# A change to a kernel

A Trainium2 kernel in raw Bass. Each change is traced through the code before it is run; then its result is given, and at the end why.

## The inputs

From the reference program:

~~~python
kernel_name = 'mk_adaln_d1_jaxref_r8_b4f02f'
~~~

The reference program's inputs, by name, type and shape:

~~~text
L0_attn_hidden_states: float32 [1, 2048, 256]
L0_attn_Wq: float32 [256, 2048]
L0_attn_bq: float32 [2048]
L0_attn_Wc: float32 [256, 1]
L0_attn_bc: float32 [1]
L0_attn_Wk: float32 [256, 128]
L0_attn_bk: float32 [128]
L0_attn_Wv: float32 [256, 128]
L0_attn_bv: float32 [128]
L0_attn_Wlk: float32 [256, 2048]
L0_attn_blk: float32 [2048]
L0_attn_Wlv: float32 [256, 2048]
L0_attn_blv: float32 [2048]
L0_attn_qn_w: float32 [128]
L0_attn_kn_w: float32 [128]
L0_attn_sink_k: float32 [16, 128]
L0_attn_sink_v: float32 [16, 128]
L0_attn_Wo: float32 [2048, 256]
L0_attn_bo: float32 [256]
L0_ffn_router_w: float32 [16, 256]
L0_ffn_w_gate: float32 [16, 256, 176]
L0_ffn_w_up: float32 [16, 256, 176]
L0_ffn_w_down: float32 [16, 176, 256]
L0_ffn_sh_gate: float32 [256, 704]
L0_ffn_sh_up: float32 [256, 704]
L0_ffn_sh_down: float32 [704, 256]
L0_ffn_sh_gate_w: float32 [256, 1]
L0_c: float32 [1, 256]
L0_wmod: float32 [256, 1536]
~~~

## The kernel

This version passes the check below. Parts that the changes do not touch are left out, as marked.

~~~python
from contextlib import ExitStack
import numpy as np
import concourse.bass as bass
from concourse import mybir
P = 128
S = 2048
HID = 256
KH = HID // P
NH = 16
HD = 128
NT = S // P
HG = 4
NG = NH // HG
NU = NG * NT
GW = HG * HD
R = 16
C = S // R
WIN = 128
ROPE = HD // 2
HALF = ROPE // 2
EPS_RMS = 1e-6
EPS_LN = 1e-5
MASKED = -1e30
# ... lines 24 to 26 left out
I_SH = 704
EG = E + 1
PADK = TOPK
TG = 512
NTG = S // TG
TPG = TG // P
BIAS_ROW = NH
NSH = -(-I_SH // P)
SHW = NSH * P
SH_COLS = 2 * KH * SHW + NSH * HID
EX_COLS = 2 * KH * I_MOE + KH * HID
NPREX = 8
EX_LOW = 2 * KH * I_MOE + HID
# ... lines 40 to 44 left out
NY = 4
# ... lines 46 to 52 stand in the diff
WCH = WCOLS // NT
# ... lines 54 to 61 left out
def bc(ap, dim, n):
    ap = ap.unsqueeze(dim)
    shape = list(ap.shape)
    shape[dim] = n
    return ap.to_broadcast(shape)
def build(nc, d):
    with ExitStack() as ctx:
        def sb(name, shape, dt=F32, stack=ctx):
            return stack.enter_context(nc.sbuf_tensor(name, shape, dt))
        def sem(name, stack=ctx):
            return stack.enter_context(nc.semaphore(name))
        psum = ctx.enter_context(nc.psum_tensor("psum", [P, 8, 512], F32))
        ident = sb("ident", [P, P])
        gates = sb("gates", [P, 2, HID])
        x_acc = sb("x_acc", [P, NT, HID])
# ... lines 77 to 83 stand in the diff
        ln_rstd = sb("ln_rstd", [P, NT])
# ... lines 85 to 89 left out
        def moments(chain, half):
            dv = nc.vector
            at = slice(half * NT // 2, (half + 1) * NT // 2)
            me, m2e, mo, m2o = (stats[:, at, c] for c in (1, 2, 4, 5))
            a, b, v = (ln_tmp[:, c, at] for c in range(3))
            dv.tensor_tensor(b, me, mo, ALU.subtract)
            chain(dv.tensor_tensor(a, me, mo, ALU.add))
            dv.tensor_scalar(ln_mean[:, at], a, 0.5, None, ALU.mult)
            chain(dv.tensor_tensor(b, b, b, ALU.mult))
            dv.tensor_tensor(a, m2e, m2o, ALU.add)
            chain(dv.tensor_scalar(b, b, 0.25, EPS_LN, ALU.mult, ALU.add))
            return dv.scalar_tensor_tensor(v, a, 1.0 / HID, b, ALU.mult, ALU.add)
        def rstd_half(half):
            at = slice(half * NT // 2, (half + 1) * NT // 2)
            return nc.gpsimd.tensor_tensor(ln_rstd[:, at], ln_tmp[:, 2, at], half_const[:, 0:NT // 2], ALU.pow)
# ... lines 105 to 111 left out
        def chain_on(eng, s):
            n = [0]
            def link(ins):
                n[0] += 1
                ins.then_inc(s, 1)
                eng.wait_ge(s, n[0])
            return link
        att = ctx.enter_context(ExitStack())
        base = [-(-nc.sbuf_base // 32) * 32]
        where = {}
        def over(name, off, shape, dt=F32):
            return nc.alloc_sbuf_tensor_at(name, shape, dt, offset=off)
        def put(name, shape, dt=F32):
            where[name] = base[0]
            t = over(name, base[0], shape, dt)
            base[0] += -(-int(np.prod(shape[1:])) * (2 if dt == BF16 else 4) // 32) * 32
            return t
        hT = put("hT", [P, KH, S])
        w_split = put("w_split", [P, 2, 2, WCOLS], F32R)
        w_out = put("w_out", [P, 2, 2, HG * HID], F32R)
# ... lines 132 to 136 left out
        cv_split = put("cv_split", [P, 2, HD], F32R)
# ... lines 138 to 140 left out
        prob = put("prob", [P, HG, LW])
        probT = put("probT", [P, 2, HG, P])
        probT_ent = put("probT_ent", [P, 2, HG, P], F32R)
# ... lines 144 to 147 left out
        squares = put("squares", [P, HG, HD])
# ... lines 149 to 156 left out
        sums = put("sums", [P, 2, HG])
# ... lines 158 to 164 stand in the diff
        assert base[0] <= 229344, base[0]
        w_first = over("w_first", where["w_split"] + 8 * WCOLS, [P, WCOLS])[:]
# ... lines 167 to 174 stand in the diff
        rows = over("rows", where["bias_qk"] + 8 * GW + 4 * NH * P, [P, 4, HD])[:]
# ... lines 176 to 190 left out
        def little(name, shape):
            t = over(name, small[0], shape)
            small[0] += -(-int(np.prod(shape[1:])) * 4 // 32) * 32
            return t[:]
        cv = little("cv", [P, HD])
        ck_r = little("ck_r", [P, 4, HALF])
        trig_c = little("trig_c", [P, 2, HALF])
        sink_kT = little("sink_kT", [P, NH])
        b_c = little("b_c", [P, 1])
# ... lines 200 to 207 stand in the diff
        lg_c = little("lg_c", [P, 1])
        nmr = little("nmr", [P, NT // 2])
        pool_t = little("pool_t", [P, 3, C // NT])
# ... lines 211 to 222 stand in the diff
            "out_low mod_out sink_high sink_low pre_done keys_low dve_step").split())
        wmod_in = [sem(f"wmod_in{n}", pre) for n in range(3)]
        x_in = [sem(f"x_in{n}", pre) for n in range(2)]
        un = ctx.enter_context(ExitStack())
# ... lines 227 to 233 stand in the diff
        t_order = (2, 0, 1)
        NPRE = NU - NT
        def tile_of(u):
            return u & (NT - 1)
        def group_of(u):
# ... lines 239 to 248 stand in the diff
            return u & 1
# ... lines 250 to 254 left out
        with nc.Block() as block:
            @block.sync
            def _(sp):
# ... lines 258 to 260 left out
                    sp.dma_start(o_stage[:], d["w_out"][group_of(e + NT), tile_of(e), :, :]).then_inc(s["o_staged"], 16)
                def load(to, name, s_in, src=None):
                    sp.dma_start(to, d[name] if src is None else src).then_inc(s_in, 16)
# ... lines 264 to 281 left out
                load(trig_c, "trig_c", kv_in)
# ... lines 283 to 290 stand in the diff
                for e in range(1, 3):
                    sp.wait_ge(s["w_low"], e)
# ... lines 293 to 296 left out
                for b in range(1, NACC):
                    sp.dma_start(acc[b].rearrange("(t p) n -> p t n", p=P), bc(pads[:, 0:HID], 1, NT + 1)).then_inc(filled, 16)
# ... lines 299 to 304 stand in the diff
                    if e < 3 + NG - 1:
# ... lines 306 to 312 left out
                sp.wait_ge(s["qk_biased"], NPRE)
                for g in range(NG):
# ... lines 315 to 320 stand in the diff
            def _(pe):
# ... lines 322 to 369 left out
                def turn_probs(u, parts, nxt2=True):
# ... lines 371 to 374 left out
                        pe.wait_ge(s["prob_own"], u + 1)
# ... lines 376 to 396 stand in the diff
                    for c in range(2):
                        pe.wait_ge(s["p_ready"], 3 * u + 2 + c)
# ... lines 399 to 511 left out
                pe.wait_ge(identb_in, 16)
# ... lines 513 to 519 stand in the diff
            @block.scalar
            def _(act):
# ... lines 522 to 546 left out
                def exps(u):
                    act.wait_ge(s["rstd_kept"], u + 1)
                    act.wait_ge(s["nmax_ready"], u + 1)
                    for c, (lo, hi) in enumerate(((0, 2 * P), (LC - 1, LC + width(u)))):
                        for h in range(HG):
                            to = c * shift(u)
                            ins = a.activation(prob[:, h, lo + to:hi + to], psum[:, SC_BANK + h, lo:hi], ACT.Exp, bias=nmx[:, c, h:h + 1],
                                               scale=rstd_q[:, h:h + 1], accum_out=sums[:, c, h:h + 1])
# ... lines 555 to 560 left out
                def keep_rstd(u):
                    act.wait_ge(s["rstd_ready"], 2 * u + 2)
                    a.copy(rstd_q[:], rstd[:, 1, :]).then_inc(s["rstd_kept"], 1)
                def probs_evac(u, parts=range(3)):
# ... lines 565 to 573 stand in the diff
# ... lines 574 to 636 left out
# ... lines 637 to 643 stand in the diff
# ... lines 644 to 669 left out
# ... lines 670 to 681 stand in the diff
                normalise(NU - 1)
# ... lines 683 to 685 left out
            def _(dve):
# ... lines 687 to 711 left out
                def maxima(u):
# ... lines 713 to 723 left out
                    v.scalar_tensor_tensor(nmx[:], mx[:], -1.0, bc(rstd_q[:], 1, 2), ALU.mult, ALU.mult).then_inc(s["nmax_ready"], 1)
# ... lines 725 to 736 stand in the diff
                                        ALU.mult).then_inc(s["ent_prob"], 1)
                    else:
# ... lines 739 to 745 stand in the diff
                    v.tensor_tensor(keys[:, 1, :, at], psum[:, K_BANK, :].rearrange("p (h t) -> p h t", h=HG), keys[:, 0, :, at].bitcast(F32),
                                    ALU.subtract).then_inc(s["k_ready"], 1)
# ... lines 748 to 763 left out
                def low_out(e):
                    dve.wait_ge(s["o_high"], e + 1)
                    at = bass.ds(tile_of(e) * OCH, OCH)
                    slot = group_of(e + NT) & 1
# ... lines 768 to 776 stand in the diff
                                    ctxT[:, 0, :, :].rearrange("p h t -> p (h t)").bitcast(F32), ALU.subtract).then_inc(s["ctx_low"], 1)
                def low_h(u):
                    dve.wait_ge(s["h_high"], u + 1)
                    v.tensor_tensor(h_now[:, 1, :, :], hT[:, :, bass.ds(tile_of(u) * P, P)], h_now[:, 0, :, :].bitcast(F32),
                                    ALU.subtract).then_inc(s["h_split"], 1)
# ... lines 782 to 788 stand in the diff
                    if prev:
# ... lines 790 to 794 left out
                    if nxt:
# ... lines 796 to 802 stand in the diff
# ... lines 803 to 814 left out
                    if nxt:
# ... lines 816 to 825 stand in the diff
                    v.tensor_copy(sv_bias[:, :, BIAS_ROW], blvT)
# ... lines 827 to 838 stand in the diff
                link(v.tensor_tensor(c_tmp[:, 1, :], cT, c_tmp[:, 2, :], ALU.mult))
                v.tensor_copy(c_rep, bc(c_tmp[:, 1, :], 2, P)).then_inc(c_spread, 1)
                def statistics(half):
                    dve.wait_ge(x_in[half], 16)
                    for i in range(half * NT // 2, (half + 1) * NT // 2):
                        v.bn_stats(stats[:, i, :], x_acc[:, i, :]).then_inc(stats_done, 1)
                    dve.wait_ge(stats_done, (half + 1) * NT // 2)
                    moments(link, half).then_inc(var_done, 1)
# ... lines 847 to 928 left out
                x1, x2 = ck[:, 0, 0:HALF], ck[:, 0, HALF:ROPE]
# ... lines 930 to 935 left out
                v.tensor_tensor(ck[:, 1, HALF:ROPE], ck_r[:, 2, :], ck_r[:, 3, :], ALU.add)
# ... lines 937 to 945 stand in the diff
# ... lines 946 to 952 left out
                inverses(NU - 1)
# ... lines 954 to 959 stand in the diff
            def _(pool):
# ... lines 961 to 976 left out
                def step(u, prev=True, nxt=True, nxt2=True, weights=True, outs=True):
                    if prev:
                        normalise(u - 1)
# ... lines 980 to 985 stand in the diff
                g.memset(sink_prob[:], 1.0).then_inc(zeroed, 1)
                pool.wait_ge(pool_const, 1)
# ... lines 988 to 995 left out
# ... lines 996 to 1001 stand in the diff
        att.close()
        with ExitStack() as ff:
            base = -(-nc.sbuf_base // 32) * 32
# ... lines 1005 to 1008 left out
            w_sh = at("w_sh", H2 + 32768, [P, 2, SH_COLS], F32R)
# ... lines 1010 to 1034 left out
            so = [0]
            def scratch(name, shape, dt=F32):
                size = int(np.prod(shape[1:])) * (2 if dt == BF16 else 4)
                t = at(name, so[0], shape, dt)
                so[0] += -(-size // 32) * 32
# ... lines 1040 to 1046 stand in the diff
            rep = scratch("rep", [P, NT, E + PADK])
# ... lines 1048 to 1068 left out
            ltri = consts[:, E:E + E * E].rearrange("p (a b) -> p a b", a=E)
# ... lines 1070 to 1076 stand in the diff
                     "y_done w_ready y_ready added0 added1 added2 fin_half fin_ready r_step pads_set")
# ... lines 1078 to 1089 left out
            def split_shared(eng, e, j):
                eng.wait_ge(f["sh_high"], 1)
                for lo, parts, width in ((j * P, 2 * KH, P), (2 * KH * SHW + j * HID, 1, HID)):
                    def cols(t):
                        if parts == 1:
                            return t[:, lo:lo + width]
                        return t[:, 0:parts * SHW].rearrange("p (c n) -> p c n", c=parts)[:, :, lo:lo + width]
                    ins = e.tensor_tensor(cols(w_sh[:, 1, :]), cols(sh_raw[:]), cols(w_sh[:, 0, :]).bitcast(F32), ALU.subtract)
                return ins
            def wait_added(eng, t):
                eng.wait_ge(f[f"added{t % NACC}"], 16 * (t // NACC + 1))
            with nc.Block() as block:
# ... lines 1102 to 1108 stand in the diff
                        sp.dma_start(stage[:, e % 2, :], d["w_ex"][e]).then_inc(f[f"ex_in{e % 2}"], 16)
# ... lines 1110 to 1149 left out
                    sp.wait_ge(f["out_stored"], 16 * NTG)
# ... lines 1151 to 1166 stand in the diff
                            ins = product(psum[0:EG, n, :], [w_rt_split[:, part, k * EG:(k + 1) * EG] for part in range(2)],
# ... lines 1168 to 1190 left out
# ... lines 1191 to 1200 stand in the diff
                        for m, bank, done in ((0, G_BANK, "gate_done"), (1, U_BANK, "up_done")):
# ... lines 1202 to 1290 left out
                    down_r(NTILE - 1)
# ... lines 1292 to 1303 stand in the diff
                        bank = 4 + 2 * (n % 2)
# ... lines 1305 to 1372 left out
                @block.gpsimd
# ... lines 1374 to 1383 stand in the diff
                    pool.wait_ge(f["idx_ready"], 1)
# ... lines 1385 to 1400 left out
# ... lines 1401 to 1427 stand in the diff
                            i = n * TPG + j
# ... lines 1429 to 1435 left out
                    def low_h2(n):
                        dve.wait_ge(f["h2_high"], n + 1)
                        cols = slice(n * TG, (n + 1) * TG)
# ... lines 1439 to 1444 stand in the diff
                    low_h2(NTG - 1)
# ... lines 1446 to 1495 left out
                    def place():
# ... lines 1497 to 1504 left out
# ... lines 1505 to 1511 stand in the diff
# ... lines 1512 to 1532 left out
                    def expert_low(e):
                        dve.wait_ge(f["ex_high"], e + 1)
                        both, half = slice(EX_LOW, EX_COLS), slice(P // 2, P)
                        v.tensor_tensor(w_ex[half, e, both], stage[half, e % 2, both], w_ex[half, e, both].bitcast(F32), ALU.subtract)
                        v.tensor_tensor(w_ex[:, e, EX_COLS:], stage[:, e % 2, 0:EX_LOW], w_ex[:, e, 0:EX_LOW].bitcast(F32), ALU.subtract).then_inc(f["ex_low"], 1)
                    def raw_low(e):
                        dve.wait_ge(f["ex_high"], e + 1)
                        both, half = slice(EX_LOW, EX_COLS), slice(P // 2, P)
# ... lines 1541 to 1548 stand in the diff
# ... lines 1549 to 1619 left out
def shape_constants():
    bf16 = mybir.dt.np(BF16)
    f = np.float32
    half = np.arange(HALF, dtype=f)
# ... lines 1624 to 1630 left out
    cur, prev = np.where(t <= s, 0, MASKED), np.where(s + P - t <= WIN, 0, MASKED)
    mask = np.stack([np.concatenate(m, 1) for m in ((cur, np.full((P, P), MASKED)), (cur, prev), (prev, cur))], 1).astype(f)
    mask_own = np.where(R * np.arange(P // R)[None, :] + R - 1 <= s, 0, MASKED).astype(f)
# ... lines 1634 to 1640 stand in the diff
# ... lines 1641 to 1644 left out
def kernel(**inputs):
# ... lines 1646 to 1653 left out
    w_sh = np.concatenate([halves(wide(a["sh_gate"])), halves(wide(a["sh_up"])), sh_down.reshape(NSH, P, HID).transpose(1, 0, 2).reshape(P, -1)], 1)
    gap = np.zeros((P // 2 - (I_MOE - P), HID), np.float32)
    w_ex = np.stack([np.concatenate([halves(np.concatenate([a["w_gate"][e], a["w_up"][e]], 1)),
# ... lines 1657 to 1662 stand in the diff
# ... lines 1663 to 1666 left out
    arrays = {
        "x": a["hidden_states"].reshape(S, HID), "w_groups": w_groups, "Wo": a["Wo"], "w_out": w_out,
# ... lines 1669 to 1675 stand in the diff
# ... lines 1676 to 1687 left out
~~~

## The check

Each version is built for the chip and then run in the instruction-level simulator with its race detector on. The run must end, and the outputs must be finite and agree with the reference within bounds. A version can fail by a data race, a semaphore race, a deadlock, NaN or inf, wrong values, a read of memory that it has not written, or a refusal by the build. The simulator fills memory that was never written with NaN and refuses most reads of bytes that still belong to an earlier tile.

## Change 1, to the kernel above

~~~diff
--- before.py
+++ after.py
@@ -46,7 +46,8 @@
 NACC = 3
 NCONST = E + E * E + TOPK + NTILE + E
 LC = 2 * P + 2
-KC = P // 2 + P // R
+PAIR_ROW = P // 2 - 2 * P // R
+FULL_ROW = P - P // R
 LW = LC + C
 WCOLS = 3 * KH * GW
 OCH = HG * HID // NT
@@ -77,7 +78,7 @@
         ln_mod = sb("ln_mod", [P, 2, HID])
         modT = sb("modT", [P, 2, 2, KH])
         sink_out = sb("sink_out", [P, HID])
-        sink_prob = sb("sink_prob", [P, NT, NH + 1])
+        sink_prob = sb("sink_prob", [P, NH + 1])
         half_const = sb("half_const", [P, 32])
         stats = sb("stats", [P, NT, 6])
         ln_mean = sb("ln_mean", [P, NT])
@@ -158,7 +159,9 @@
         inv = put("inv", [P, 2, HG])
         mask = put("mask", [P, 3, 2 * P], BF16)
         mask_own = put("mask_own", [P, P // R])
-        cv_both = put("cv_both", [P, HD], F32R)
+        cv_both = put("cv_both", [P, NG, HD], F32R)
+        cv_sink = put("cv_sink", [P, 2, NG, HD], F32R)
+        sink_rows = put("sink_rows", [P, 2, NG, HD])
         o_stage = put("o_stage", [P, OCH])
         o_gated = put("o_gated", [P, OCH])
         w_stage = put("w_stage", [P, WCH])
@@ -167,8 +170,11 @@
         w_mod = over("w_mod", where["w_split"] + 12 * WCOLS, [P, 3, KH, 512])[:]
         mod_g = over("mod_g", where["w_split"] + 12 * WCOLS, [P, 2, HID])[:]
         wo_first = over("wo_first", where["w_out"] + 8 * HG * HID, [P, HG, HID])[:]
-        wo_raw = over("wo_raw", where["w_split"], [P, NH, HID])[:]
-        sv_bias = over("sv_bias", where["w_split"] + 4 * NH * HID, [P, NH, P])[:]
+        cv_masked = over("cv_masked", where["squares"] + 8 * HD, [P, 2, HD])[:]
+        bo_rep = over("bo_rep", where["sink_rows"] + 4 * NG * HD, [P, HID])[:]
+        sh_early = over("sh_early", where["hT"], [P, SH_COLS])[:]
+        wo_raw = over("wo_raw", where["w_split"] + 2048, [P, NH, HID])[:]
+        sv_bias = over("sv_bias", where["w_out"], [P, NH, P])[:]
         sink_vT = over("sink_vT", where["bias_qk"], [P, NH])[:]
         blvT = over("blvT", where["bias_qk"] + 4 * NH, [P, NH])[:]
         trigT = over("trigT", where["bias_qk"] + 8 * GW, [3 * HALF, S])[:]
@@ -200,8 +206,8 @@
         cT = little("cT", [P, KH])
         c_tmp = little("c_tmp", [P, 3, KH])
         ck_t = little("ck_t", [P, 4])
-        bmask = little("bmask", [P, C // NT + 1])
-        row_on = bmask[:, C // NT:C // NT + 1]
+        bmask = little("bmask", [P, C // NT + 2])
+        row_on = [bmask[:, C // NT + n:C // NT + n + 1] for n in range(2)]
         cv_twice = over("cv_twice", where["squares"], [P, HD])[:]
         ent_twice = over("ent_twice", where["squares"] + 8 * HD, [P, KH, C])[:]
         lg_s = little("lg_s", [P, 2, NT])
@@ -211,12 +217,12 @@
         row_junk = little("row_junk", [P, 1])
         assert small[0] <= where["v_ring"] + 12 * GW
         pre = ctx.enter_context(ExitStack())
-        (c_in, ident_in, trig_in, wc_in, kv_in, sink_in, identb_in, wfirst_in, exp_c, c_spread, bo_zeroed, zeroed, pool_const, tables_done, wo_in, nmr_ready, xhat_ready, wc_ready, lg_summed,
+        (c_in, ident_in, trig_in, wc_in, kv_in, sink_in, identb_in, wfirst_in, exp_c, c_spread, zeroed, pool_const, tables_done, wo_in, nmr_ready, xhat_ready, wc_ready, lg_summed,
          tables_ready, mod_done, mod_raw, mod_turned, modT_ready, stats_done, var_done, rstd_done, h_ready, h_turned, hT_ready, first_high,
          first_low, lg_out, lg_turned, rest_ready, shifted, exp_pool, wts_ready, wts_turned, blk_ready, ent_done, ent_ready,
          kv_done, ck_biased, ck_ss, ck_var, ck_rstd, ck_ready, ck_turned, ckT_ready, cv_ready, cv_high, wo_ready, out_high,
          out_low, mod_out, sink_high, sink_low, pre_done, keys_low, dve_step) = (sem(n, pre) for n in (
-            "c_in ident_in trig_in wc_in kv_in sink_in identb_in wfirst_in exp_c c_spread bo_zeroed zeroed pool_const tables_done wo_in nmr_ready xhat_ready wc_ready lg_summed "
+            "c_in ident_in trig_in wc_in kv_in sink_in identb_in wfirst_in exp_c c_spread zeroed pool_const tables_done wo_in nmr_ready xhat_ready wc_ready lg_summed "
             "tables_ready mod_done mod_raw mod_turned modT_ready stats_done var_done rstd_done h_ready h_turned hT_ready first_high "
             "first_low lg_out lg_turned rest_ready shifted exp_pool wts_ready wts_turned blk_ready ent_done ent_ready "
             "kv_done ck_biased ck_ss ck_var ck_rstd ck_ready ck_turned ckT_ready cv_ready cv_high wo_ready out_high "
@@ -227,7 +233,7 @@
         names = ("bias_in mask_in keys_set w_staged w_high w_low o_staged o_gated o_high o_low h_high h_split k_projected v_projected "
                  "qk_biased qk_squared ms_ready rstd_ready rstd_kept swap_ready rot_own rot_added rot_ready k_turned q_turned k_high k_ready q_high qk_ready v_out "
                  "scored own_masked max_done nmax_ready exps_done inv_ready sink_kept prob_ready ent_prob prob_own p_turned p_ready p_low ctx_done ctx_ready ctx_low "
-                 "out_done acc_done sv_in sv_zeroed sv_set sv_used sink_sum")
+                 "out_done acc_done rows_in cv_on sums_ready rows_high cv_set ones_set bo_in bo_gated bo_added stats_kept mom_step var_kept rstd_set sh_early sv_in sv_zeroed sv_set sv_used sink_sum")
         s = {n: sem(n, un) for n in names.split()}
         K_BANK, Q_BANK, V_BANK, SC_BANK, T_BANK = 0, 1, 2, 3, 7
         t_banks = (K_BANK, Q_BANK, T_BANK)
@@ -239,10 +245,8 @@
             return (u >> 4) & (NG - 1)
         def width(u):
             return (tile_of(u) + 1) * P // R
-        def rows_of(u):
-            return P if paired(u) else max(width(u), KC)
         def paired(u):
-            return width(u) < P // 2
+            return width(u) <= PAIR_ROW
         def shift(u):
             return P // 2 if paired(u) else 0
         def par_of(u):
@@ -283,8 +287,7 @@
                 load(sink_kT, "sink_kT", sink_in)
                 load(ident_b[:], "ident_b", identb_in)
                 load(wo_first, "Wo", wo_in, d["Wo"][0:GW, :].rearrange("(h p) n -> p h n", p=P))
-                sp.wait_ge(bo_zeroed, 1)
-                load(sink_out[BIAS_ROW:BIAS_ROW + 1, :], "bo", sink_in)
+                load(sink_rows[:], "sink_rows", s["rows_in"], d["sink_rows"].rearrange("n p g h -> p n g h"))
                 load(mask[:], "mask", s["mask_in"])
                 load(mask_own[:], "mask_own", s["mask_in"])
                 chunk(0)
@@ -299,6 +302,9 @@
                 for e in range(3, NPRE):
                     sp.dma_start(xs[(e - 3) * 2 * P:(e - 2) * 2 * P, :].rearrange("(t p) n -> p t n", p=P), bc(pads, 1, 2)).then_inc(filled, 16)
                     sp.wait_ge(s["w_low"], e)
+                    if e == 6:
+                        sp.wait_ge(s["cv_set"], 2)
+                        load(bo_rep, "bo", s["bo_in"], d["bo"].partition_broadcast(P))
                     if e == 4:
                         sp.sem_clear(range(c_in.num, x_in[1].num + 1))
                     chunk(e)
@@ -315,6 +321,8 @@
                     load(wo_raw[:, g * HG:(g + 1) * HG, :], "Wo", s["sv_in"], d["Wo"][g * GW:(g + 1) * GW, :].rearrange("(h p) n -> p h n", p=P))
                 load(sink_vT, "sink_vT", s["sv_in"])
                 load(blvT, "blvT", s["sv_in"])
+                sp.wait_ge(s["h_split"], NU)
+                load(sh_early, "w_sh", s["sh_early"])
                 sp.wait_ge(s["w_staged"], 16 * NPRE)
                 sp.wait_ge(s["o_staged"], 16 * NPRE)
             @block.tensor
@@ -376,21 +384,24 @@
                     if nxt2 and parts[0] != 2:
                         pe.wait_ge(s["qk_biased"], u + 3)
                     for c in parts:
-                        lo, n = (LC, rows_of(u)) if c == 2 else (c * P, P)
+                        lo, n = (LC if c == 2 else c * P), P
                         for h in range(HG):
                             ins = t.transpose(psum[0:n, t_banks[c], h * P:(h + 1) * P], prob[:, h, lo:lo + n], ident[:])
                         ins.then_inc(s["p_turned"], 1)
                 def context(u, nxt2=True):
+                    if u == 0:
+                        pe.wait_ge(s["cv_set"], 2)
                     pe.wait_ge(s["v_out"], u + 1)
                     pe.wait_ge(s["p_ready"], 3 * u + 1)
                     if nxt2:
                         pe.wait_ge(s["v_out"], u + 3)
-                    n = rows_of(u)
-                    ent = [probT_ent[0:n, part, :, :].rearrange("p h t -> p (h t)") for part in range(2)]
+                    ent = [probT_ent[:, part, :, :].rearrange("p h t -> p (h t)") for part in range(2)]
                     if paired(u):
-                        cvs = [cv_both[:], None, cv_both[:]]
+                        cvs = [cv_both[:, group_of(u), :], None, cv_both[:, group_of(u), :]]
+                    elif tile_of(u) < NT - 1:
+                        cvs = [cv_sink[:, part, group_of(u), :] for part in (0, 1, 0)]
                     else:
-                        cvs = [cv_split[0:n, 0, :], cv_split[0:n, 1, :], cv_split[0:n, 0, :]]
+                        cvs = [cv_split[:, part, :] for part in (0, 1, 0)]
                     t.matmul(psum[:, V_BANK, :], cvs[0], ent[0], start=True, stop=True)
                     if not paired(u):
                         t.matmul(psum[:, V_BANK, :], cvs[1], ent[0], start=False, stop=True, skip_group_check=True)
@@ -513,7 +524,7 @@
                 run_steps(step)
                 sink_shares()
                 turn_probs(NU - 1, t_order[:1], False)
-                pe.wait_ge(s["sink_sum"], 1)
+                pe.wait_ge(s["sink_sum"], 2)
                 turn_probs(NU - 1, t_order[1:], False)
                 context(NU - 1, False)
                 output(NU - 1, False)
@@ -565,9 +576,8 @@
                     for n in parts:
                         c = t_order[n]
                         act.wait_ge(s["p_turned"], 3 * u + n + 1)
-                        n = rows_of(u) if c == 2 else P
-                        to = probT_ent[0:n, 0, :, :] if c == 2 else probT[:, c, :, :]
-                        a.copy(to.rearrange("p h t -> p (h t)"), psum[0:n, t_banks[c], :]).then_inc(s["p_ready"], 1)
+                        to = probT_ent[:, 0, :, :] if c == 2 else probT[:, c, :, :]
+                        a.copy(to.rearrange("p h t -> p (h t)"), psum[:, t_banks[c], :]).then_inc(s["p_ready"], 1)
                 def ctx_evac(u):
                     act.wait_ge(s["ctx_done"], u + 1)
                     a.copy(ctxT[:, 0, :, :].rearrange("p h t -> p (h t)"), psum[:, V_BANK, :]).then_inc(s["ctx_ready"], 1)
@@ -637,7 +647,7 @@
                 modulate(3)
                 act.wait_ge(kv_in, 64)
                 a.copy(norm_rest[:], rows[:, 2:4, ROPE:HD]).then_inc(rest_ready, 1)
-                act.wait_ge(sink_in, 32)
+                act.wait_ge(sink_in, 16)
                 a.copy(sink_split[:, 0, :], sink_kT).then_inc(sink_high, 1)
                 act.wait_ge(shifted, 1)
                 a.activation(pool_a[0:NT, :], pool_a[0:NT, :], ACT.Exp).then_inc(exp_pool, 1)
@@ -670,12 +680,16 @@
                 act.wait_ge(cv_ready, 1)
                 a.copy(cv_split[:, 0, :], cv).then_inc(cv_high, 1)
                 act.wait_ge(cv_ready, 2)
-                a.activation(cv_both[:], cv_twice, ACT.Identity, scale=row_on).then_inc(cv_high, 1)
+                a.activation(cv_masked[:, 0, :], cv, ACT.Identity, scale=row_on[0])
+                a.activation(cv_masked[:, 1, :], cv_twice, ACT.Identity, scale=row_on[1]).then_inc(s["cv_on"], 1)
                 act.wait_ge(ck_turned, 1)
                 a.copy(ckT[:], psum[:, 3, 256:256 + C]).then_inc(ckT_ready, 1)
                 act.wait_ge(ckT_ready, 1)
                 for h in range(HG):
                     a.copy(keys[:, 0, h, LC:LW], ckT[:]).then_inc(s["keys_set"], 1)
+                act.wait_ge(s["sums_ready"], 2)
+                a.copy(cv_both[:], sink_rows[:, 1, :, :]).then_inc(s["rows_high"], 1)
+                a.copy(cv_sink[:, 0, :, :], sink_rows[:, 0, :, :]).then_inc(s["rows_high"], 1)
                 act.wait_ge(pre_done, 1)
                 split_weights(0)
                 run_steps(step)
@@ -725,12 +739,22 @@
                 def inverses(u):
                     dve.wait_ge(s["exps_done"], u + 1)
                     ent = prob[:, :, LC:LC + P].rearrange("p h (a c) -> p h a c", a=2)
+                    flat = prob[:].rearrange("p h c -> p (h c)")
+                    def own_rows(row):
+                        return flat[:, LC + row:LC + row + (HG - 1) * (LW + 1) + 1:LW + 1]
                     if tile_of(u) == 0:
-                        v.memset(ent[:, :, :, width(u):P // 2 - P // R], 0.0)
-                    if width(u) == P // 2:
-                        v.memset(prob[:, :, LC + width(u):LC + KC], 0.0)
+                        v.memset(prob[:, :, LC + width(u):LC + P // 2 - 1], 0.0)
+                        v.memset(prob[:, :, LC + P // 2 + width(u):LC + P], 0.0).then_inc(s["ones_set"], 1)
+                        dve.wait_ge(s["ones_set"], group_of(u) + 1)
+                        for row in (PAIR_ROW + HG, P // 2 + PAIR_ROW + HG, FULL_ROW):
+                            v.memset(own_rows(row), 1.0)
+                    if width(u) == PAIR_ROW + P // R:
+                        v.memset(prob[:, :, LC + width(u):LC + FULL_ROW], 0.0)
                     v.reciprocal(inv[:], sums[:]).then_inc(s["inv_ready"], 1)
                     dve.wait_ge(s["inv_ready"], u + 1)
+                    if tile_of(u) < NT - 1:
+                        for row in ((PAIR_ROW, P // 2 + PAIR_ROW) if paired(u) else (FULL_ROW + HG,)):
+                            v.tensor_tensor(own_rows(row), prob[:, :, LC - 1 + shift(u)], inv[:, 1, :], ALU.mult)
                     at = slice(LC, LC + width(u))
                     if paired(u):
                         v.tensor_tensor(ent[:, :, :, 0:width(u)], bc(ent[:, :, 1, 0:width(u)], 2, 2), bc(bc(inv[:, 1, :], 2, 2), 3, width(u)),
@@ -739,7 +763,7 @@
                         v.tensor_tensor(prob[:, :, at], prob[:, :, at], bc(inv[:, 1, :], 2, width(u)), ALU.mult).then_inc(s["ent_prob"], 1)
                 def keep_sink(u):
                     dve.wait_ge(s["inv_ready"], u + 1)
-                    v.tensor_tensor(sink_prob[:, tile_of(u), bass.ds(group_of(u) * HG, HG)], prob[:, :, LC - 1 + shift(u)], inv[:, 1, :], ALU.mult).then_inc(s["sink_kept"], 1)
+                    v.tensor_tensor(sink_prob[:, group_of(u) * HG:(group_of(u) + 1) * HG], prob[:, :, LC - 1], inv[:, 1, :], ALU.mult).then_inc(s["sink_kept"], 1)
                 def low_parts(u):
                     dve.wait_ge(s["k_high"], u + 1)
                     at = bass.ds(par_of(u) * P, P)
@@ -768,9 +792,8 @@
                     v.tensor_tensor(w_out[:, slot, 1, at], o_gated[:], w_out[:, slot, 0, at].bitcast(F32), ALU.subtract).then_inc(s["o_low"], 1)
                 def low_probs(u):
                     dve.wait_ge(s["p_ready"], 3 * u + 1)
-                    n = rows_of(u)
-                    v.tensor_tensor(probT_ent[0:n, 1, :, :].rearrange("p h t -> p (h t)"), psum[0:n, T_BANK, :],
-                                    probT_ent[0:n, 0, :, :].rearrange("p h t -> p (h t)").bitcast(F32), ALU.subtract).then_inc(s["p_low"], 1)
+                    v.tensor_tensor(probT_ent[:, 1, :, :].rearrange("p h t -> p (h t)"), psum[:, T_BANK, :],
+                                    probT_ent[:, 0, :, :].rearrange("p h t -> p (h t)").bitcast(F32), ALU.subtract).then_inc(s["p_low"], 1)
                 def low_ctx(u):
                     dve.wait_ge(s["ctx_ready"], u + 1)
                     v.tensor_tensor(ctxT[:, 1, :, :].rearrange("p h t -> p (h t)"), psum[:, V_BANK, :],
@@ -782,7 +805,20 @@
                 def accumulate(u):
                     dve.wait_ge(s["out_done"], u + 1)
                     i = tile_of(u)
+                    if NT + NT // 2 <= u < 2 * NT + NT // 2:
+                        dve.wait_ge(s["bo_added"], u - NT - NT // 2 + 1)
                     v.tensor_tensor(x_acc[:, i, :], x_acc[:, i, :], psum[:, V_BANK, 0:HID], ALU.add).then_inc(s["acc_done"], 1)
+                def low_both():
+                    half = slice(P // 2, P)
+                    dve.wait_ge(s["rows_high"], 1)
+                    v.tensor_tensor(cv_both[half, :, :], sink_rows[half, 1, :, :], cv_both[half, :, :].bitcast(F32), ALU.subtract).then_inc(s["cv_set"], 1)
+                def keep_stats(u):
+                    dve.wait_ge(s["acc_done"], u + 1)
+                    i = tile_of(u)
+                    v.bn_stats(stats[:, i, :], x_acc[:, i, :]).then_inc(s["stats_kept"], 1)
+                    if i == NT // 2 - 1:
+                        dve.wait_ge(s["stats_kept"], NT // 2)
+                        moments(chain_on(dve, s["mom_step"]), 0).then_inc(s["var_kept"], 1)
                 def step(u, prev=True, nxt=True, nxt2=True, weights=True, outs=True):
                     if outs:
                         gate_out(u - 1)
@@ -796,7 +832,7 @@
                         dve.wait_ge(s["qk_biased"], u + 2)
                         rotate_own(u + 1)
                         swap_parts(u + 1)
-                    if prev:
+                    if prev and tile_of(u - 1) == NT - 1:
                         keep_sink(u - 1)
                     if nxt:
                         mean_square(u + 1, 0)
@@ -816,10 +852,14 @@
                         low_parts(u + 1)
                     if prev:
                         accumulate(u - 1)
+                    if u == 0:
+                        low_both()
+                    if u - 2 >= NU - NT:
+                        keep_stats(u - 2)
                     if u == NU - HG:
                         sink_values()
                 def sink_values():
-                    dve.wait_ge(s["v_projected"], NPRE)
+                    dve.wait_ge(s["out_done"], NPRE)
                     v.memset(sv_bias, 0.0).then_inc(s["sv_zeroed"], 1)
                     dve.wait_ge(s["sv_zeroed"], 1)
                     dve.wait_ge(s["sv_in"], 16 * (NG + 2))
@@ -827,12 +867,13 @@
                     v.tensor_copy(sv_bias.rearrange("p h t -> p (h t)")[:, 0:(NH - 1) * (P + 1) + 1:P + 1], sink_vT).then_inc(s["sv_set"], 1)
                 def sink_evac():
                     dve.wait_ge(s["sv_used"], 1)
+                    dve.wait_ge(s["sink_sum"], 1)
                     v.scalar_tensor_tensor(sink_out[:], psum[:, K_BANK, 0:HID], 0.5, sink_out[:], ALU.mult, ALU.add).then_inc(s["sink_sum"], 1)
                 def sink_gate():
-                    dve.wait_ge(s["sink_sum"], 1)
+                    dve.wait_ge(s["sink_sum"], 2)
                     v.tensor_tensor(sink_out[:], sink_out[:], gates[:, 0, :], ALU.mult).then_inc(s["sink_sum"], 1)
                 link = chain_on(dve, dve_step)
-                v.memset(sink_out[:], 0.0).then_inc(bo_zeroed, 1)
+                v.memset(sink_out[:], 0.0).then_inc(s["sink_sum"], 1)
                 dve.wait_ge(exp_c, 1)
                 link(v.tensor_scalar(c_tmp[:, 1, :], c_tmp[:, 0, :], 1.0, None, ALU.add))
                 link(v.reciprocal(c_tmp[:, 2, :], c_tmp[:, 1, :]))
@@ -937,9 +978,6 @@
                 v.tensor_copy(ck[:, 1, ROPE:HD], ck[:, 0, ROPE:HD]).then_inc(ck_ready, 1)
                 dve.wait_ge(cv_high, 1)
                 v.tensor_tensor(cv_split[:, 1, :], cv, cv_split[:, 0, :].bitcast(F32), ALU.subtract)
-                dve.wait_ge(cv_high, 2)
-                half = slice(P // 2, P)
-                v.scalar_tensor_tensor(cv_both[half, :], cv_twice[half, :], row_on[half, :], cv_both[half, :].bitcast(F32), ALU.mult, ALU.subtract)
                 dve.wait_ge(s["keys_set"], HG)
                 for h in range(HG):
                     ins = v.tensor_tensor(keys[:, 1, h, LC:LW], ckT[:], keys[:, 0, h, LC:LW].bitcast(F32), ALU.subtract)
@@ -954,6 +992,7 @@
                 keep_sink(NU - 1)
                 sink_gate()
                 low_probs(NU - 1)
+                keep_stats(NU - 2)
                 low_ctx(NU - 1)
                 accumulate(NU - 1)
             @block.gpsimd
@@ -980,6 +1019,24 @@
                     if nxt:
                         scale_k(u + 1)
                         factor_q(u + 1)
+                    if u == 0:
+                        low_rows()
+                    elif u == NT:
+                        pool.wait_ge(s["bo_in"], 16)
+                        g.tensor_tensor(bo_rep, bo_rep, gates[:, 0, :], ALU.mult).then_inc(s["bo_gated"], 1)
+                    elif NT < u <= 2 * NT:
+                        add_bo(u)
+                    elif u == NU - NT + NT // 2 + 2:
+                        pool.wait_ge(s["var_kept"], 1)
+                        rstd_half(0).then_inc(s["rstd_set"], 1)
+                def low_rows():
+                    pool.wait_ge(s["rows_high"], 2)
+                    g.tensor_tensor(cv_sink[:, 1, :, :], sink_rows[:, 0, :, :], cv_sink[:, 0, :, :].bitcast(F32), ALU.subtract).then_inc(s["cv_set"], 1)
+                def add_bo(u):
+                    pool.wait_ge(s["bo_gated"], 1)
+                    pool.wait_ge(s["acc_done"], u - NT // 2)
+                    i = tile_of(u - NT // 2 - 1)
+                    g.tensor_tensor(x_acc[:, i, :], x_acc[:, i, :], bo_rep, ALU.add).then_inc(s["bo_added"], 1)
                 g.memset(half_const[:], -0.5).then_inc(pool_const, 1)
                 g.memset(keys[:].bitcast(F32), 0.0).then_inc(zeroed, 1)
                 g.memset(v_ring[:, 3, :], 0.0).then_inc(zeroed, 1)
@@ -996,6 +1053,10 @@
                 factor_q(0)
                 pool.wait_ge(ck_var, 1)
                 g.tensor_tensor(ck_t[:, 2:3], ck_t[:, 1:2], half_const[:, 0:1], ALU.pow).then_inc(ck_rstd, 1)
+                pool.wait_ge(s["rows_in"], 16)
+                pool.wait_ge(s["cv_on"], 1)
+                for n in (1, 0):
+                    g.tensor_tensor(sink_rows[:, n, :, :], sink_rows[:, n, :, :], bc(cv_masked[:, n, :], 1, NG), ALU.add).then_inc(s["sums_ready"], 1)
                 run_steps(step)
                 normalise(NU - 1)
         pre.close()
@@ -1040,7 +1101,7 @@
                 return t
             sh_raw = scratch("sh_raw", [P, SH_COLS])
             h_tmp = scratch("h_tmp", [P, 2, TPG, HID])
-            spT = scratch("spT", [NH + 1, S])
+            spT = scratch("spT", [NH + 1, P])
             lgT = scratch("lgT", [EG, S])
             lg = scratch("lg", [P, NT, EG])
             pr = scratch("pr", [P, NT, E + PADK])
@@ -1070,7 +1131,7 @@
             jota = consts[:, E + E * E:E + E * E + TOPK]
             tota = consts[:, E + E * E + TOPK:E + E * E + TOPK + NTILE]
             eota = consts[:, E + E * E + TOPK + NTILE:NCONST]
-            names = ("out_stored rt_in id_in sh_in sh_high sh_first sh_split rt_high rt_split sp_turned spT_ready sink_added acc_step stats2 var2 rstd2 step2 "
+            names = ("out_stored rt_in id_in sh_high sh_split rt_high rt_split sp_turned spT_ready sink_added acc_step stats2 var2 rstd2 step2 "
                      "norm_half h2_ready h2_turned h2_high h2T_ready lgT_done lgT_ready lg_turned lg_shifted lg_exp sel_ready rank_done idx_ready "
                      "router_done e_ready gate_done up_done silu_done su_done act_high act_low down_done y_step y_added acc_set "
                      "ex_in0 ex_in1 both_in ex_high ex_low scattered h_turned h_high h_split gu_done silu_r_done act_done a_turned a_high a_split "
@@ -1102,7 +1163,6 @@
                 @block.sync
                 def _(sp):
                     sp.dma_start(w_rt[:].rearrange("p (k n) -> p k n", k=KH), d["w_rt"].rearrange("(k p) n -> p k n", p=P)).then_inc(f["rt_in"], 16)
-                    sp.dma_start(sh_raw[:], d["w_sh"]).then_inc(f["sh_in"], 16)
                     sp.dma_start(tri_in[:], d["tri"]).then_inc(f["rt_in"], 16)
                     sp.dma_start(consts[:], d["consts"].partition_broadcast(P)).then_inc(f["rt_in"], 16)
                     def load_expert(e):
@@ -1151,16 +1211,9 @@
                 @block.tensor
                 def _(pe):
                     t = nc.tensor
-                    for i in range(NT):
-                        ins = t.transpose(psum[0:NH + 1, i // TPG, (i % TPG) * P:(i % TPG + 1) * P], sink_prob[:, i, :], ident[:])
-                        if i % TPG == TPG - 1:
-                            ins.then_inc(f["sp_turned"], 1)
-                    for p in range(NT // 2):
-                        pe.wait_ge(f["spT_ready"], 2 * p // TPG + 1)
-                        for j in range(2):
-                            i = 2 * p + j
-                            ins = t.matmul(psum[:, (4 + p) % 8, j * HID:(j + 1) * HID], spT[:, i * P:(i + 1) * P], sink_out[0:NH + 1, :], start=True, stop=True)
-                        ins.then_inc(f["acc_step"], 1)
+                    t.transpose(psum[0:NH + 1, 0, 0:P], sink_prob[:], ident[:]).then_inc(f["sp_turned"], 1)
+                    pe.wait_ge(f["spT_ready"], 1)
+                    t.matmul(psum[:, 1, 0:HID], spT[:], sink_out[0:NH + 1, :], start=True, stop=True).then_inc(f["acc_step"], 1)
                     def logits(n):
                         pe.wait_ge(f["h2T_ready"], n + 1)
                         for k in range(KH):
@@ -1191,10 +1244,8 @@
                     def up(g):
                         n, j = g // NSH, g % NSH
                         b = g % 2
-                        if g < 2:
-                            pe.wait_ge(f["sh_first"], g + 1)
-                        elif g < NSH:
-                            pe.wait_ge(f["sh_split"], g - 1)
+                        if g < NSH:
+                            pe.wait_ge(f["sh_split"], g + 1)
                         if g >= 2:
                             pe.wait_ge(f["su_done"], g - 1)
                         rhs = [[h2[:, part, k, n * TG:(n + 1) * TG] for part in range(2)] for k in range(KH)]
@@ -1292,12 +1343,11 @@
                 @block.scalar
                 def _(act):
                     a = nc.scalar
-                    for b in range(NTG):
-                        act.wait_ge(f["sp_turned"], b + 1)
-                        a.copy(spT[:, b * TG:(b + 1) * TG], psum[0:NH + 1, b, :]).then_inc(f["spT_ready"], 1)
+                    act.wait_ge(f["sp_turned"], 1)
+                    a.copy(spT[:], psum[0:NH + 1, 0, 0:P]).then_inc(f["spT_ready"], 1)
                     act.wait_ge(f["rt_in"], 48)
                     a.copy(w_rt_split[:, 0, 0:KH * EG], w_rt[:]).then_inc(f["rt_high"], 1)
-                    act.wait_ge(f["sh_in"], 16)
+                    act.wait_ge(s["sh_early"], 16)
                     a.copy(w_sh[:, 0, :], sh_raw[:]).then_inc(f["sh_high"], 1)
                     def turn_high(n):
                         act.wait_ge(f["h2_turned"], n + 1)
@@ -1374,10 +1424,10 @@
                 def _(pool):
                     g = nc.gpsimd
                     g.iota(rows[:, :, ROW - 1].bitcast(U32), [[P, NT]], base=0, channel_multiplier=1).then_inc(f["id_in"], 1)
-                    for half in range(2):
-                        pool.wait_ge(f["var2"], half + 1)
-                        rstd_half(half).then_inc(f["rstd2"], 1)
-                    for j in range(2, NSH):
+                    split_shared(pool, g, 0).then_inc(f["sh_split"], 1)
+                    pool.wait_ge(f["var2"], 1)
+                    rstd_half(1).then_inc(f["rstd2"], 1)
+                    for j in range(1, NSH):
                         split_shared(pool, g, j).then_inc(f["sh_split"], 1)
                     pool.wait_ge(f["id_in"], 1)
                     pool.wait_ge(filled, 16 * NFILL)
@@ -1401,27 +1451,21 @@
                 def _(dve):
                     v = nc.vector
                     link = chain_on(dve, f["step2"])
-                    def add_share(p):
-                        dve.wait_ge(f["acc_step"], p + 1)
-                        x2 = x_acc[:, 2 * p:2 * p + 2, :].rearrange("p a n -> p (a n)")
-                        v.tensor_tensor(x2, x2, psum[:, (4 + p) % 8, :], ALU.add).then_inc(f["sink_added"], 1)
-                    def statistics(p):
-                        dve.wait_ge(f["sink_added"], p + 1)
-                        for i in (2 * p, 2 * p + 1):
-                            v.bn_stats(stats[:, i, :], x_acc[:, i, :]).then_inc(f["stats2"], 1)
-                    for half in range(2):
-                        first = half * NT // 4
-                        add_share(first)
-                        for p in range(first + 1, first + NT // 4):
-                            add_share(p)
-                            statistics(p - 1)
-                        statistics(first + NT // 4 - 1)
-                        dve.wait_ge(f["stats2"], (half + 1) * NT // 2)
-                        moments(link, half).then_inc(f["var2"], 1)
+                    def last_tile():
+                        dve.wait_ge(f["acc_step"], 1)
+                        v.tensor_tensor(x_acc[:, NT - 1, :], x_acc[:, NT - 1, :], psum[:, 1, 0:HID], ALU.add).then_inc(f["sink_added"], 1)
+                        dve.wait_ge(f["sink_added"], 1)
+                        v.bn_stats(stats[:, NT - 1, :], x_acc[:, NT - 1, :]).then_inc(f["stats2"], 1)
+                        dve.wait_ge(f["stats2"], 1)
+                        dve.wait_ge(s["stats_kept"], NT - 1)
+                        moments(link, 1).then_inc(f["var2"], 1)
                     dve.wait_ge(f["rt_high"], 1)
                     v.tensor_tensor(w_rt_split[:, 1, 0:KH * EG], w_rt[:], w_rt_split[:, 0, 0:KH * EG].bitcast(F32), ALU.subtract).then_inc(f["rt_split"], 1)
                     def norm(n):
-                        dve.wait_ge(f["rstd2"], n // 2 + 1)
+                        if n < 2:
+                            dve.wait_ge(s["rstd_set"], 1)
+                        else:
+                            dve.wait_ge(f["rstd2"], 1)
                         if n >= 2:
                             dve.wait_ge(f["h2_ready"], n - 1)
                         for j in range(TPG):
@@ -1439,6 +1483,7 @@
                         bank = 4 + 2 * (n % 2)
                         v.tensor_tensor(h2[:, 1, :, cols], psum[:, bank:bank + KH, :], h2[:, 0, :, cols].bitcast(F32), ALU.subtract).then_inc(f["h2T_ready"], 1)
                     norm(0)
+                    last_tile()
                     for n in range(1, NTG):
                         norm(n)
                         low_h2(n - 1)
@@ -1505,7 +1550,7 @@
                         link(v.tensor_scalar(ex_t[:, 3, :], ex_t[:, 2, :], float(P), None, ALU.mult))
                         link(v.tensor_tensor(pos[:], rk[:, 0:NT, :], bc(ex_t[:, 3, :], 1, NT), ALU.add))
                     def positions():
-                        dve.wait_ge(f["sh_split"], NSH - 2)
+                        dve.wait_ge(f["sh_split"], NSH)
                         link(v.tensor_tensor(hot[:], bc(slot_of[:], 2, TOPK), bc(bc(jota, 1, NT), 3, E), ALU.is_equal))
                         link(v.tensor_tensor(hot[:], hot[:], bc(pos[:], 2, TOPK), ALU.mult))
                         link(v.tensor_reduce(pos_f[:], hot[:].rearrange("p t j e -> p (t j) e"), AX, ALU.add))
@@ -1541,8 +1586,6 @@
                         v.tensor_tensor(w_ex[half, e, both], raw_both[half, e - NPREX + 1, :], w_ex[half, e, both].bitcast(F32), ALU.subtract)
                         raw = w_ex[:, e, EX_COLS:].bitcast(F32)
                         v.tensor_tensor(w_ex[:, e, EX_COLS:], raw, w_ex[:, e, 0:EX_LOW].bitcast(F32), ALU.subtract).then_inc(f["ex_low"], 1)
-                    for j in range(2):
-                        split_shared(dve, v, j).then_inc(f["sh_first"], 1)
                     shift_logits()
                     softmax()
                     select()
@@ -1634,7 +1677,8 @@
     trigT = np.ascontiguousarray(trig[:, 0:NT].transpose(2, 3, 1, 0).reshape(3 * HALF, S).astype(f))
     trig_c = np.ascontiguousarray(trig[:, NT, 0:2].astype(f))
     bmask = (np.arange(P)[:, None] // R == np.arange(C // NT)[None, :]).astype(f)
-    bmask = np.concatenate([bmask, (np.arange(P)[:, None] % (P // 2) < P // 2 - P // R).astype(f)], 1)
+    row = np.arange(P)[:, None]
+    bmask = np.concatenate([bmask, (row < FULL_ROW).astype(f), (row % (P // 2) < PAIR_ROW).astype(f)], 1)
     tri = np.stack([s < t, np.ones((P, P), bool)], 1).astype(bf16)
     e = np.arange(E, dtype=f)
     consts = np.concatenate([P * e, (e[None, :] <= e[:, None]).astype(f).ravel(), np.arange(1, TOPK + 1, dtype=f), np.arange(NTILE, dtype=f), e])
@@ -1657,6 +1701,11 @@
                                      halves(np.concatenate([a["w_down"][e], gap, a["w_down"][e, P:], gap]))], 1) for e in range(E)])
     w_groups = np.stack([a["Wlk"], a["Wq"], a["Wlv"]]).reshape(3, KH, P, NG, GW).transpose(3, 2, 0, 1, 4)
     w_groups = w_groups.reshape(NG, P, NT, WCH).transpose(0, 2, 1, 3)
+    sink_rows = np.zeros((2, P, NG, HD), np.float32)
+    sinks, biases = (w.reshape(NG, HG, HD).transpose(1, 0, 2) for w in (a["sink_v"], a["blv"]))
+    sink_rows[0, FULL_ROW:FULL_ROW + HG], sink_rows[0, FULL_ROW + HG:P] = biases, sinks
+    for row in (PAIR_ROW, P // 2 + PAIR_ROW):
+        sink_rows[1, row:row + HG], sink_rows[1, row + HG:row + 2 * HG] = sinks, biases
     w_out = a["Wo"].reshape(NG, HG, P, HID).transpose(0, 2, 1, 3).reshape(NG, P, NT, OCH).transpose(0, 2, 1, 3)
     w_diag = np.zeros((3, HALF, 2, 2, 2, HALF), np.float32)
     at = np.arange(HALF)
@@ -1669,7 +1718,7 @@
         "Wk": a["Wk"], "Wv": a["Wv"], "wc": a["Wc"].reshape(HID), "w_first": w_groups[0].transpose(1, 0, 2), "bc": a["bc"],
         "bias_qk": np.concatenate([a["blk"].reshape(NG, GW), a["bq"].reshape(NG, GW)], 1),
         "w_diag": w_diag, "rows": np.stack([a["bk"], a["bv"], a["kn_w"], a["qn_w"]]),
-        "sink_kT": a["sink_k"].T, "sink_vT": a["sink_v"].T, "blvT": a["blv"].reshape(NH, HD).T, "bo": a["bo"],
+        "sink_kT": a["sink_k"].T, "sink_vT": a["sink_v"].T, "blvT": a["blv"].reshape(NH, HD).T, "bo": a["bo"], "sink_rows": sink_rows,
         "w_rt": np.concatenate([a["router_w"].T, a["sh_gate_w"]], 1),
         "w_sh": w_sh, "w_ex": w_ex,
         "cT": a["L0_c"].reshape(KH, P).T, "wmod": a["L0_wmod"],
~~~

### Trace

1. Hunks in order.
   - Constants: PAIR_ROW = 64-16 = 48, FULL_ROW = 128-8 = 120; KC goes.
   - Buffers: `sink_prob` becomes [P,17]; `cv_both` grows, `cv_sink` and `sink_rows` are new; overlays `cv_masked`, `bo_rep`, `sh_early` are new, `wo_raw` and `sv_bias` move; `bmask` gains a column.
   - Semaphores: `bo_zeroed` goes, about 16 names join `s`.
   - `paired` changes and `rows_of` goes.
   - SP: loads of `sink_rows`, `bo_rep`, `sh_early`.
   - PE: full 128-row entry transposes and new `cvs`.
   - ACT: `cv_masked`, then copies to `cv_both` and `cv_sink`.
   - DVE: `own_rows`, sparse `keep_sink`, `low_both`, `keep_stats`.
   - Pool: sums, `low_rows`, `add_bo`, `rstd_half(0)`.
   - Second phase: one share for tile 15, pool does all of `split_shared`, `last_tile` after `norm(0)`.
   - Host: masks and `sink_rows`.

2. Prob rows, tile 0. Width is 8 and shift 64, so exps write columns LC+63 to LC+71. The memsets clear LC+8..LC+62 and LC+72..LC+127, leaving the sink column LC+63 intact. `ones_set` is waited at group+1, then ones go to rows 52+h, 116+h and 120+h. `own_rows` steps LW+1, so head h gets row+h. Sinks go to rows 48+h and 112+h. The entry product writes rows 0..7 of both halves. Does the raw exp in row 63 leak? `row % 64 < PAIR_ROW` makes cv zero there and host `sink_rows[1]` is zero, so the product is zero. The ones in rows 120..123 also meet zeros.

3. Middle and last tiles. Tile 5: width 48, exps reach LC+111, row 112 untouched. Tile 6: width 56, unpaired; the test `width(u) == PAIR_ROW + P // R` is 56 and clears rows 56..119, while exps overwrote 0..55. Rows 120..123 still hold ones, matching the host's biases; `own_rows(124)` holds sinks, matching `FULL_ROW + HG`. Tile 14: width 120, no overlap. Tile 15: all 128 rows are entries, `cv_split` is used, and its sinks go through `sink_prob`. Column 16 stays 1.0, so blv reaches tile 15 once. At tile 0 of the next group all is reset.

4. Does `keep_sink` now starve a waiter, since `sink_kept` rises 4 times, not 64? The printed `exps` waits only on `rstd_kept` and `nmax_ready`. No printed line waits on `sink_kept`; the middle of the ACT and PE steps is not printed. The new product reads the sink column inside `inverses`, before `ent_prob`, in the same place where the entries are scaled.

5. cv build. `cv_masked` lies at squares+1024, the bytes of `ent_twice`. ACT writes it after `cv_ready` 2, when the cv_twice product that used `ent_twice` has been evacuated. Pool waits `rows_in` 16 and `cv_on` 1, adds both, and gives `sums_ready` 2. ACT waits 2, copies, `rows_high` 1 then 2. `low_both` waits 1 and `low_rows` 2; each increments `cv_set`. PE waits 2 before `context(0)`. A cycle? The tail `context(NU-1)` after the loop puts `context(u-1)` in step u, so both increments come from step 0 while PE waits in step 1. Pool gives `ck_rstd` before waiting on `cv_on`, so the ck chain is not blocked. The new operands are SBUF on Pool, with same-quadrant starts in `low_both` (64..127).

6. The `bo_rep` overlay starts 2048 bytes into `sink_rows`, exactly `sink_rows[:,1]`. SP waits `cv_set` 2, after ACT's copy and DVE's read. Pool at u=16 waits `bo_in` 16. `low_rows` used only `sink_rows[:,0]`.

7. `add_bo`. At u=17, i=8 and acc_done ≥ 9, so accumulate(8) is in. At u=25, i=0 and acc_done ≥ 17. At u=32, i=7 and acc_done ≥ 24. DVE accumulate(24) (tile 8) waits bo_added ≥ 1; accumulate(32) (tile 0) waits 9, which is pool u=25; accumulate(39) waits 16. Each tile is ordered on both sides, and every tile gets bo once. DVE step 25 waits for pool step 17, whose acc_done wait is only for 9: no cycle.

8. `keep_stats`. Steps 50..63 give 48..61, the tail gives 62: 15 increments, tiles 0..14. In step 57 tile 7 gives stats_kept 8, then moments(0). Pool's u = 64-16+8+2 = 58 waits `var_kept`. `last_tile` waits stats_kept 15; its moments use columns 8..15, apart from half 0. By step 50, tile 0's accumulate(48) is its last addition.

9. `sh_early`. SH_COLS = 3072+1536 = 4608, so 18432 bytes; hT is 16384, so 2048 spill into w_split. `wo_raw` now takes 2048..18431 of slot 0 (24576 bytes). Its extra bytes are Wq low-part columns, covered by `qk_biased` NPRE. `sv_bias` needs 8192 bytes and w_out slot 0 is 8192; group 2 is its last user, and `wait_ge(s["out_done"], NPRE)` closes that. Group 3 is in slot 1. The SP load waits `h_split` 64, after the last hT read. `sh_raw` is the first scratch at offset 0, as hT was; the helper `at` is not printed. ACT waits `s["sh_early"]` 16 in the second phase; whether any hidden line clears `s` between the blocks cannot be seen, and the printed closes are `pre` and `att`.

10. Sink sums. memset gives 1, `sink_evac` waits 1 and gives 2, `sink_gate` waits 2, and PE waits 2 before refilling K_BANK. `sink_in` has one load, 16, matching ACT's wait.

11. Second-phase PSUM. The transpose is in bank 0 and the share in bank 1. logits(0) writes bank 0 after h2T_ready 1, and `low_h2(0)` follows `last_tile` on DVE, which waited `acc_step`, hence ACT's copy. logits(1) on bank 1 needs `low_h2(1)`, later still. PE queues the share before h2 transposes and depends only on ACT. `norm(0)` and `norm(1)` need `rstd_set`; `norm(2)` needs `rstd2`, which follows pool's slice 0 and var2. `positions` waits sh_split 6, and six are produced. No cycle.

12. Space: cv_both +1536, cv_sink +4096, sink_rows +4096, less 1020 of sink_prob, about +8.7 KB against `assert base[0] <= 229344`. The total cannot be formed from printed lines. `bmask` stays in 64 bytes (36 and 40 both round up).

13. Weighing: no printed line gives a fault. The riskiest new access is the `sh_early` DMA over hT and w_split while group 3 still runs; `sp.wait_ge(s["h_split"], NU)` with `wo_raw` shifted by 2048 closes it. What remains is the unseen space total and unseen waits. The expected result is a pass.

Verdict before the run: it passes the check (chance of passing: 77 in 100).

### Result

The version read memory that it had not written, or went out of bounds.

~~~text
RuntimeError: Attempt to read data for sbuf tensor sh_raw_13982 (id: 123) accessed memory that's potentially conflicting with
  - sh_early_93 (line 124, 
~~~

## Trying a fix

The message, cut after "(line 124,", says that a read through `sh_raw_13982` (id 123) met bytes held by `sh_early_93`. The change loads "w_sh" through `sh_early` over `hT` and deletes the second-phase DMA into `sh_raw`. ACT waits `s["sh_early"]` 16, then reads through `sh_raw[:]`, a separate allocation that nothing has written; `split_shared` does the same on Pool. Matching addresses and a sound wait do not transfer ownership, because the simulator refuses most reads of bytes that still belong to another tensor. The load line started it. A repair must write and read through one tensor and keep the 18432 bytes reserved in the scratch area. Binding the name `sh_raw` to that tensor serves both printed readers and any left-out one. The other new overlays, `cv_masked` and `bo_rep`, are read through their own names.

~~~diff
--- before.py
+++ after.py
@@ -173,5 +173,5 @@
         cv_masked = over("cv_masked", where["squares"] + 8 * HD, [P, 2, HD])[:]
         bo_rep = over("bo_rep", where["sink_rows"] + 4 * NG * HD, [P, HID])[:]
-        sh_early = over("sh_early", where["hT"], [P, SH_COLS])[:]
+        sh_early = over("sh_early", where["hT"], [P, SH_COLS])
         wo_raw = over("wo_raw", where["w_split"] + 2048, [P, NH, HID])[:]
         sv_bias = over("sv_bias", where["w_out"], [P, NH, P])[:]
@@ -323,5 +323,5 @@
                 load(blvT, "blvT", s["sv_in"])
                 sp.wait_ge(s["h_split"], NU)
-                load(sh_early, "w_sh", s["sh_early"])
+                load(sh_early[:], "w_sh", s["sh_early"])
                 sp.wait_ge(s["w_staged"], 16 * NPRE)
                 sp.wait_ge(s["o_staged"], 16 * NPRE)
@@ -1100,5 +1100,6 @@
                 so[0] += -(-size // 32) * 32
                 return t
-            sh_raw = scratch("sh_raw", [P, SH_COLS])
+            sh_raw = sh_early
+            so[0] += 4 * SH_COLS
             h_tmp = scratch("h_tmp", [P, 2, TPG, HID])
             spT = scratch("spT", [NH + 1, P])
~~~

ACT and Pool now read the tensor that the DMA wrote, so the ownership conflict should go. The scratch offset still advances by 4 * 4608 = 18432 bytes, a multiple of 32, so later buffers stay put. The likely remaining risk is the left-out `at` helper: its base must equal `where["hT"]`, or a neighbour could overlap the weights. A later fault in the stretch that the stopped run never reached is also possible. Passing is the more probable outcome. Chance of passing: 82 in 100.

The patched version passed the check.

The run confirms that one shared handle quiets the ownership refusal. If both bases agree, the program moves the same bytes in the same order as before, so the patch quiets the check, and it gives up nothing of the change. The left-out `at` was named as a risk; no printed line compares the bases. The three hunks were only run together, and the patched version was not run on a chip.

## Why change 1 failed

The rule that decides the case is ownership: for most reads, bytes are read through the tensor that wrote them. It comes from the message and the stated check. Before the change, `sp.dma_start(sh_raw[:], d["w_sh"])` wrote the tensor that was read, and ACT waited for `sh_in`.

A chip keeps no tensor names, so it would find the right bytes if the two bases agree; both are formed by the same rounding of `nc.sbuf_base`. ACT waits for `s["sh_early"]` at 16, which the Trainium skill's DMA page says means that all data has landed. Only the checker objects; the failing version was not run on a chip.

The trace in hindsight. Step 9 went wrong. It wrote "`sh_raw` is the first scratch at offset 0, as hT was", took equal addresses to be enough, and turned to whether the semaphore survives. It had both names before it and never asked who writes `sh_raw`. The printed diff and the stated check were enough to answer that.

Step 13 then called this very load the riskiest access but closed it with `sp.wait_ge(s["h_split"], NU)`, which orders the overwrite of hT and says nothing about the later read. Its sentence "no printed line gives a fault" is false: the diff deletes the only printed write to `sh_raw` and keeps its reads.

Step 6 is loose: `bo_rep` takes 1024 bytes from offset 2048, so it covers the first half of `sink_rows[:, 1]`, not exactly all of it. Step 1 says that about 16 names join `s`; the diff adds 14, from `rows_in` to `sh_early`. These sums recount correctly: 4608 columns, 18432 bytes, a spill of 2048, 15 kept statistics, and `bo_added` thresholds of 1, 9 and 16.

To carry over. When a load is moved to an earlier phase through an overlay, check that every later read goes through the tensor that the load wrote, or a view of it; for most reads, equal addresses and a correct semaphore wait do not satisfy this simulator.
